# A change to a kernel

A Trainium2 kernel in raw Bass. Each change is traced through the code before it is run; then its result is given, and at the end why.

## The inputs

From the reference program:

~~~python
kernel_name = 'mk_macaron_d4_jaxref_r8_a52e1c'
~~~

The reference program's inputs, by name, type and shape:

~~~text
L0_attn_x: float32 [8, 256, 128]
L0_attn_w_qkv: float32 [128, 384]
L0_attn_w_out: float32 [128, 128]
L0_ffn_wqkv: float32 [2, 128, 1536]
L0_ffn_q_scale: float32 [2, 64]
L0_ffn_k_scale: float32 [2, 64]
L0_ffn_wo: float32 [2, 512, 128]
L0_ffn_ln_g: float32 [2, 128]
L0_ffn_ln_b: float32 [2, 128]
L0_ffn_w1: float32 [2, 128, 682]
L0_ffn_b1: float32 [2, 682]
L0_ffn_w2: float32 [2, 341, 128]
L0_ffn_b2: float32 [2, 128]
L1_attn_w_qkv: float32 [128, 384]
L1_attn_b_qkv: float32 [384]
L1_attn_w_out: float32 [128, 128]
L1_attn_b_out: float32 [128]
L1_ffn_W_fc: float32 [512, 128]
L1_ffn_W_proj: float32 [128, 512]
L2_attn_random_phases: float32 [128]
L2_attn_W_mag: float32 [128, 128]
L2_attn_b_mag: float32 [128]
L2_attn_W_q: float32 [128, 128]
L2_attn_b_q: float32 [128]
L2_attn_ln_g: float32 [512]
L2_attn_ln_b: float32 [512]
L2_attn_W1: float32 [256, 512]
L2_attn_b1: float32 [256]
L2_attn_W2: float32 [128, 256]
L2_attn_b2: float32 [128]
L2_ffn_W: float32 [128, 128]
L2_ffn_b: float32 [128]
L2_ffn_V_r: float32 [128, 32]
L2_ffn_C: float32 [128, 32]
L3_attn_gamma: float32 [128]
L3_attn_w_qkva: float32 [384, 128]
L3_ffn_ln1_g: float32 [128]
L3_ffn_ln1_b: float32 [128]
L3_ffn_ln2_g: float32 [128]
L3_ffn_ln2_b: float32 [128]
L3_ffn_mha_wq: float32 [2, 128, 16, 8]
L3_ffn_mha_bq: float32 [2, 16, 8]
L3_ffn_mha_wk: float32 [2, 128, 16, 8]
L3_ffn_mha_bk: float32 [2, 16, 8]
L3_ffn_mha_wv: float32 [2, 128, 16, 8]
L3_ffn_mha_bv: float32 [2, 16, 8]
L3_ffn_mha_wo: float32 [2, 16, 8, 128]
L3_ffn_mha_bo: float32 [2, 128]
L3_ffn_mha_rw: float32 [128, 2]
L3_ffn_mha_rb: float32 [2]
L3_ffn_ffn_rw: float32 [128, 8]
L3_ffn_ffn_rb: float32 [8]
L3_ffn_fw1: float32 [8, 128, 256]
L3_ffn_fw2: float32 [8, 256, 128]
~~~

## The kernel

This version passes the check below. Parts that the changes do not touch are left out, as marked.

~~~python
from contextlib import ExitStack
import numpy as np
import concourse.bass as bass
from concourse import mybir
F32 = mybir.dt.float32
BF16 = mybir.dt.bfloat16
U32 = mybir.dt.uint32
ALU = mybir.AluOpType
ACT = mybir.ActivationFunctionType
AXX = mybir.AxisListType.X
P = 128
BATCH, SEQ = 8, 256
# ... lines 13 to 24 left out
HEADS, KD = 16, P // 16
# ... lines 26 to 41 left out
CONST, CONST_N = packed([("ident", P), ("center", P), ("mean", P),
# ... lines 43 to 70 left out
        self.eng, self.sem, self.n = eng, sem, 0
# ... lines 72 to 74 left out
    def wait_ge(self):
        self.eng.wait_ge(self.sem, self.n)
# ... lines 77 to 107 left out
        self.ps = ctx.enter_context(nc.psum_tensor("ps", [P, BANKS, BANK], F32))
# ... lines 109 to 151 left out
    def wait_ge(self, eng, flag, n):
        if n > 0:
            eng.wait_ge(flag.sem, flag.at(n))
# ... lines 155 to 166 left out
class Norm(Stage):
# ... lines 168 to 179 left out
    def center(self, c):
        self.k.mm(self.k.ps[:, self.centers[c], :], self.k.K("center"), self.src[:, chunk(c)]).then_inc(self.centered.sem, 1)
# ... lines 182 to 184 left out
    def square(self, eng, c):
        self.wait_ge(eng, self.centered, c + 1)
        self.k.nc.scalar.activation(self.sq[:, chunk(c)], self.k.ps[:, self.centers[c], :], ACT.Square).then_inc(self.squared.sem, 1)
    def invert(self, eng, c):
        k, S, sd = self.k, self.k.nc.scalar, self.sd[:, chunk(c)]
        self.wait_ge(eng, self.summed, c + 1)
        S.activation(sd, k.ps[:, self.means[c], :], ACT.Ln, bias=k.C(self.eps)).then_inc(self.logged.sem, 1)
        self.wait_ge(eng, self.logged, c + 1)
        S.activation(sd, sd, ACT.Exp, scale=-0.5).then_inc(self.inverted.sem, 1)
    def finish(self, eng, ch, c):
        k, x, V, d = self.k, self.k.ps[:, self.centers[c], :], self.k.nc.vector, self.dst[:, chunk(c)]
        self.wait_ge(eng, self.inverted, c + 1)
        if self.scale is None:
            h = V.tensor_tensor(d, x, self.sd[:, chunk(c)], ALU.mult)
        else:
            ch.did(V.scalar_tensor_tensor(d, x, k.C(self.scale), self.sd[:, chunk(c)], ALU.mult, ALU.mult))
            ch.wait_ge()
            h = V.tensor_scalar(d, d, k.C(self.shift), None, ALU.add)
        h.then_inc(self.done.sem, 1)
    def tensor(self, eng, src_ready=None):
        for c in range(NCHUNK + 1):
            if c < NCHUNK:
                if src_ready is not None:
                    src_ready(eng, c)
                self.center(c)
            if c > 0:
                self.mean(eng, c - 1)
    def scalar(self, eng):
        self.k.nc.scalar.preload_act_table_set("natural_log_exp_and_others")
        for c in range(NCHUNK + 1):
            if c < NCHUNK:
                self.square(eng, c)
            if c > 0:
                self.invert(eng, c - 1)
    def vector(self, eng, ch, each=None):
        for c in range(NCHUNK):
            self.finish(eng, ch, c)
            if each is not None and c:
                each(eng, ch, c - 1)
        if each is not None:
            each(eng, ch, NCHUNK - 1)
def shift_scalar(S, src, dst, cs):
    return S.activation(dst[0:64, cs], src[0:64, cs], ACT.Copy)
def shift_vector(V, src, dst, cs):
    dv, sv = seqs(dst[64:P, cs]), seqs(src[64:P, cs])
    V.memset(dv[:, :, 0:1], 0.0)
    return V.tensor_copy(dv[:, :, 1:SEQ], sv[:, :, 0:SEQ - 1])
class L0Norm(Stage):
    def __init__(self, k):
        super().__init__(k, "l0_norm")
        self.arena.take(2 * CHUNK + 4 * 2 * SEQ)
        self.norm = Norm(k, k.X, k.X0, "eps5", self.arena.take(TOKENS), self.arena.take(TOKENS))
    def tensor(self, eng, ch):
        self.norm.tensor(eng)
    def scalar(self, eng, ch):
        n = self.norm
        self.k.nc.scalar.preload_act_table_set("natural_log_exp_and_others")
        n.square(eng, 0)
        n.square(eng, 1)
        n.invert(eng, 0)
        n.square(eng, 2)
        n.invert(eng, 1)
        n.square(eng, 3)
        n.invert(eng, 2)
        n.wait_done(eng, 0)
        self.attend.shift_low(eng, 0)
        n.invert(eng, 3)
    def vector(self, eng, ch):
        n = self.norm
        for x in range(4):
            self.attend.make_table(x)
        n.finish(eng, ch, 0)
        n.wait_done(eng, 0)
        self.attend.shift_high(eng, 0)
# ... lines 259 to 265 stand in the diff
        a = self.arena
        self.l, self.w = l, f"L0f{l}"
        self.H = [a.take(CHUNK) for _ in range(2)]
        self.tabs = [a.take(2 * SEQ).rearrange("p (t s) -> p t s", t=2) for _ in range(4)]
        self.y = [a.take(self.BLOCKS * CHUNK).rearrange("p (i s) -> p i s", i=self.BLOCKS) for _ in range(2)]
        self.prod = [a.take(2 * CHUNK).rearrange("p (t s) -> p t s", t=2) for _ in range(3)]
        self.sq = [a.take(CHUNK) for _ in range(self.BLOCKS)]
        small = self.sq[4].rearrange("p (z x m) -> p z x m", x=4, m=16)
        self.sums, self.norms2, self.trial, self.wide = self.sq[5], small[:, 0], small[:, 1], self.sq[6:8]
        self.va = [a.take(3 * INNER).rearrange("p (x c) -> p x c", x=3) for _ in range(3)]
        self.prob = [a.take(4 * SEQ).rearrange("p (j t s) -> p j t s", j=4, t=2) for _ in range(2)]
        self.probT = [a.take(2 * SEQ).rearrange("p (j t s) -> p j t s", j=2, t=2) for _ in range(4)]
        self.oT = [a.take(4 * SEQ).rearrange("p (j s) -> p j s", j=4) for _ in range(2)]
        self.spare = self.prob[1].rearrange("p j t s -> p (j t s)").rearrange("p (t s) -> p t s", t=2)
        self.rn = [a.take(64).rearrange("p (x m) -> p x m", x=4) for _ in range(2)]
        self.mx, self.negm, self.total, self.rinv = ([a.take(8) for _ in range(2)] for _ in range(4))
        C, N, G = NCHUNK, self.BLOCKS * NCHUNK, self.GROUPS
        self.low_shifted, self.high_shifted = self.sig("low_shifted", C), self.sig("high_shifted", C)
        self.projected, self.squared, self.rotated, self.placed = (self.sig(n, N) for n in ("projected", "squared", "rotated", "placed"))
        self.norm_summed, self.norm_copied, self.columned = (self.sig(n, C) for n in ("norm_summed", "norm_copied", "columned"))
        self.rooted, self.rn_ready, self.mixed = (self.sig(n, k_) for n, k_ in (("rooted", C), ("rn_ready", C), ("mixed", 32 * BATCH)))
        self.clamped, self.logged = self.sig("clamped", C), self.sig("logged", C)
        self.widened, self.spread, self.normed = self.sig("widened", BATCH), self.sig("spread", BATCH), self.sig("normed", G)
        self.valued, self.v_copied = self.sig("valued", self.TILES * C), self.sig("v_copied", self.TILES * C)
        self.half_scored = self.sig("half_scored", G - self.LATE)
        self.scored, self.topped, self.weighed, self.o_copied = (self.sig(n, G) for n in ("scored", "topped", "weighed", "o_copied"))
        self.exped, self.inverted, self.scaled, self.turned, self.turn_copied = (
            self.sig(n, 2 * G) for n in ("exped", "inverted", "scaled", "turned", "turn_copied"))
        self.summed, self.added = self.sig("summed", BATCH), self.sig("added", BATCH)
    def steps(self):
        return range(-6, self.GROUPS + 3)
    def pair_at(self, G):
        return G + 6 if G + 6 < 4 * NCHUNK else None
    def value_at(self, G):
        return G + 3 if 1 <= G + 3 < 2 * BATCH else None
    def normed_at(self, G):
        return (G + 2) // 4 if G % 4 == 2 and 0 <= G + 2 < self.GROUPS else None
    def keyed_at(self, G, b):
        return self.normed_at(G - 1 - b)
    def shifted_at(self, G):
        return (G + 7) // 4 if G % 4 == 1 and (G + 7) // 4 < NCHUNK else None
    def block_bank(self, n):
        return n % 4 if n < self.BLOCKS else 4 + (n // 2 + 1 + n % 2) % 2
    def value_bank(self, v):
        return 4 + (v + 1) % 2
    def prod_at(self, n):
        if n < self.BLOCKS:
            return (self.prod + [self.spare])[n % 4], 2 * ((n - 4) // 2 + 1)
        return self.prod[(n + 1) % 3], 2 * ((n - 3) // 2 + 1)
    def read(self, eng, n):
        self.wait_ge(eng, self.squared, min(n, self.BLOCKS * NCHUNK))
        self.wait_ge(eng, self.rotated, min(n, self.BLOCKS * NCHUNK))
    def batch_at(self, G):
        return (G - 4) // 2 if G >= 4 and G % 2 == 0 else None
    def live(self, G):
        return 0 <= G < self.GROUPS
    def project(self, eng, G, second):
        k, z = self.k, self.pair_at(G)
        n = 2 * z + second
        c, i = n // self.BLOCKS, n % self.BLOCKS
        if i == 0:
            self.wait_ge(eng, self.low_shifted, c + 1)
            self.wait_ge(eng, self.high_shifted, c + 1)
        if n < self.BLOCKS:
            self.read(eng, n - 3)
        else:
            self.read(eng, n - (2 if second else 0))
            self.wait_ge(eng, self.v_copied, z - 2 if second else z - 3)
        k.mm(k.ps[:, self.block_bank(n), :], k.wp(self.w, "qkv")[:, i * P:(i + 1) * P], self.H[c % 2]).then_inc(self.projected.sem, 1)
    def value(self, eng, v):
        k = self.k
        c, at = v // self.TILES, v % self.TILES * P
        if v > 1:
            self.read(eng, 2 * v + 5)
        self.wait_ge(eng, self.v_copied, v - 1)
        k.mm(k.ps[:, self.value_bank(v), :], self.H[c % 2][:, at:at + P], k.wp(self.w, "qkv")[:, 2 * INNER:3 * INNER]).then_inc(self.valued.sem, 1)
    def norm_sums(self, eng, c):
        k = self.k
        self.wait_ge(eng, self.squared, self.BLOCKS * (c + 1))
        self.wait_ge(eng, self.normed, 4 * c)
        for half in range(2):
            for m in range(4):
                o = k.mm(k.ps[32 * m:32 * m + 32, 7, :], k.K("headsum"), self.sq[2 * m + half], start=half == 0, stop=half == 1)
        o.then_inc(self.norm_summed.sem, 1)
    def score(self, eng, G):
        k, mm = self.k, self.k.mm
        b, g, at = G // 2, G % 2, G // 2 % PER * SEQ
        y = self.y[b // PER % 2]
        if G < 2:
            self.wait_ge(eng, self.normed, G + 1)
        if self.r == 0 and G == 0:
            eng.wait_ge(k.ready, 1)
        self.wait_ge(eng, self.exped, 2 * (G - 1 if self.late(G) and self.late(G - 1) else G))
        for js in ((0, 1), (2, 3)) if self.late(G) else ((0, 1, 2, 3),):
            if js == (2, 3):
                o.then_inc(self.half_scored.sem, 1)
                self.wait_ge(eng, self.half_scored, G - self.LATE + 1)
            for x in range(2):
                for w in range(2):
                    for j in js:
                        rows = slice(32 * j, 32 * j + 32)
                        mm(self.scores(G, j)[w * WINDOW:(w + 1) * WINDOW], k.shifted[x][rows], k.local[x][rows, 3 * WINDOW * w:3 * WINDOW * w + SEQ], start=x == 0, stop=False)
            self.wait_ge(eng, self.placed, self.BLOCKS * (b // PER) + 4)
            self.wait_ge(eng, self.normed, G + 1)
            for t in range(2):
                for half in range(2):
                    for w in range(2):
                        q0 = at + t * P + w * WINDOW
                        for j in js:
                            rows = slice(32 * j, 32 * j + 32)
                            kb = y[rows, 4 + 2 * g + half, at:at + SEQ]
                            o = mm(self.scores(G, j)[w * WINDOW:(w + 1) * WINDOW, t * P:(t + 1) * P], y[rows, 2 * g + half, q0:q0 + WINDOW],
                                   self.keys(kb, w) if t else kb[:, 0:P], start=False, stop=half == 1)
        o.then_inc(self.scored.sem, 1)
    def late(self, G):
        return G >= self.LATE
    def scores(self, G, j):
        if self.late(G):
            return self.k.ps[:, 2 * (G % 2) + j % 2, j // 2 * SEQ:(j // 2 + 1) * SEQ]
        return self.k.ps[:, j, 0:SEQ]
    def all_scores(self, G):
        ps = self.k.ps
        if self.late(G):
            return ps[:, 2 * (G % 2):2 * (G % 2) + 2, :].rearrange("p x (y t s) -> p y x t s", y=2, t=2)
        return ps[:, 0:4, 0:SEQ].rearrange("p (y x) (t s) -> p y x t s", y=2, t=2)
    def keys(self, y, w):
        parts = y.rearrange("p (x s) -> p x s", s=WINDOW)
# ... lines 393 to 399 stand in the diff
        k, G, p = self.k, q // 2, q % 2
        self.wait_ge(eng, self.scaled, q + 1)
        bank = self.turn_bank(q)
        if bank != 6:
            self.read(eng, self.BLOCKS * NCHUNK)
            self.wait_ge(eng, self.v_copied, min(G + 4, self.TILES * NCHUNK))
            self.wait_ge(eng, self.turn_copied, q - 1)
        elif p:
            self.wait_ge(eng, self.turn_copied, q)
        else:
            self.wait_ge(eng, self.o_copied, G)
            self.wait_ge(eng, self.added, min((G - 1) // 2, self.OUT_AWAY))
        for j in range(2):
            for t in range(2):
                o = k.nc.tensor.transpose(k.ps[:, bank, (2 * j + t) * P:(2 * j + t + 1) * P], self.prob[G % 2][:, 2 * p + j, t, :], k.K("ident"))
        o.then_inc(self.turned.sem, 1)
    def weigh(self, eng, G):
# ... lines 417 to 422 stand in the diff
            pt = self.probT[(2 * G + p) % 4]
            for x, (t, s0, n) in enumerate(((0, 0, P), (1, 0, WINDOW), (1, WINDOW, WINDOW))):
                for j in range(2):
                    h, at = 4 * g + 2 * p + j, p * SEQ + t * P + s0
                    o = mm(k.ps[L0_DIM * j:L0_DIM * (j + 1), 6, at:at + n], va[:, x, h * L0_DIM:(h + 1) * L0_DIM], pt[:, j, t, s0:s0 + n])
        o.then_inc(self.weighed.sem, 1)
    def sum_heads(self, eng, b):
        k = self.k
        self.wait_ge(eng, self.o_copied, 2 * b + 2 if b >= self.OUT_AWAY else 2 * b + 3)
        if b == self.OUT_AWAY:
            self.wait_ge(eng, self.normed, self.GROUPS)
        elif b > self.OUT_AWAY:
            self.wait_ge(eng, self.added, b)
        for j in range(4):
            o = k.mm(k.ps[:, self.out_bank(b), 0:SEQ], k.wp(self.w, "wo")[:, j * P:(j + 1) * P], self.oT[b % 2][:, j, :], start=j == 0, stop=j == 3)
        o.then_inc(self.summed.sem, 1)
    def tensor(self, eng, ch):
        k, ps = self.k, self.k.ps
        if self.r < DEPTH:
            eng.wait_ge(k.loaded[self.w], 16)
        for G in self.steps():
            c = self.normed_at(G)
            if self.live(G):
                self.score(eng, G)
# ... lines 447 to 458 stand in the diff
                self.norm_sums(eng, c)
            if self.value_at(G) is not None:
                self.value(eng, self.value_at(G))
            if c is not None:
                self.wait_ge(eng, self.norm_copied, c + 1)
                for x in range(4):
                    o = k.nc.tensor.transpose(ps[:, 7, x * P:(x + 1) * P], self.sums[:, x * P:(x + 1) * P], k.K("ident"))
                o.then_inc(self.columned.sem, 1)
            if self.live(G - 1):
# ... lines 468 to 489 stand in the diff
        self.glu.norm.center(c)
    def shift_next(self, eng, c):
        self.wait_ge(eng, self.valued, self.TILES * NCHUNK)
        self.wait_ge(eng, self.rotated, self.BLOCKS * NCHUNK)
        self.wait_ge(eng, self.added, PER * (c + 1))
    def spread_norms(self, eng, c, b):
        k = self.k
        self.wait_ge(eng, self.widened, PER * c + b + 1)
        self.wait_ge(eng, self.clamped, c + 1)
        self.wait_ge(eng, self.normed, 2 * (PER * c + b))
        for g in range(2):
            for t in range(2):
                at, wide = g * SEQ + t * P, (2 * t + g) * P
                o = k.nc.tensor.transpose(k.ps[:, 7, at:at + P], self.wide[b][:, wide:wide + P], k.K("ident"))
        o.then_inc(self.spread.sem, 1)
    def exps(self, eng, G, p):
        k, S = self.k, self.k.nc.scalar
        b, g = G // 2, G % 2
        rn = self.rn[b // PER % 2]
        if p == 0:
            self.wait_ge(eng, self.topped, G + 1)
        self.wait_ge(eng, self.turned, 2 * (G - 2) + p + 1)
        for j in (2 * p, 2 * p + 1):
            for t in range(2):
                at = 2 * j + t
                o = S.activation(self.prob[G % 2][:, j, t, :], self.scores(G, j)[:, t * P:(t + 1) * P], ACT.Exp, bias=self.negm[G % 2][:, at:at + 1],
                                 scale=rn[:, 2 * (b % PER) + t, 4 * g + j:4 * g + j + 1], accum_out=self.total[G % 2][:, at:at + 1])
        o.then_inc(self.exped.sem, 1)
    def square(self, eng, G, second):
        n = 2 * self.pair_at(G) + second
        c, i = n // self.BLOCKS, n % self.BLOCKS
        self.wait_ge(eng, self.rotated, n + 1)
        self.wait_ge(eng, self.norm_summed, c)
        if i >= 4:
            self.wait_ge(eng, self.spread, PER * c)
        self.k.nc.scalar.activation(self.sq[i], self.k.ps[:, self.block_bank(n), :], ACT.Square).then_inc(self.squared.sem, 1)
    def shift_low(self, eng, c):
        self.wait_ge(eng, self.valued, self.TILES * (c - 1))
        shift_scalar(self.k.nc.scalar, self.k.X0[:, chunk(c)], self.H[c % 2], slice(0, CHUNK)).then_inc(self.low_shifted.sem, 1)
    def scalar(self, eng, ch):
        k, ps, S = self.k, self.k.ps, self.k.nc.scalar
        S.preload_act_table_set("natural_log_exp_and_others")
        for G in self.steps():
            c = self.normed_at(G)
            if c is not None:
                self.wait_ge(eng, self.norm_summed, c + 1)
                S.activation(self.sums, ps[:, 7, :], ACT.Copy).then_inc(self.norm_copied.sem, 1)
            if self.live(G):
                self.exps(eng, G, 0)
            if c is not None:
                rn = self.rn[c % 2]
                self.wait_ge(eng, self.clamped, c + 1)
                S.activation(rn, self.norms2, ACT.Ln, bias=k.C("zero")).then_inc(self.logged.sem, 1)
                self.wait_ge(eng, self.logged, c + 1)
                S.activation(rn, rn, ACT.Exp, scale=-0.5).then_inc(self.rooted.sem, 1)
            if self.live(G):
                self.exps(eng, G, 1)
# ... lines 547 to 574 stand in the diff
        i = n % self.BLOCKS
        self.wait_ge(eng, self.projected, n + 1)
        prod, placed = self.prod_at(n)
        self.wait_ge(eng, self.placed, placed)
        x = self.k.ps[:, self.block_bank(n), :].rearrange("p (b s) -> p b s", b=PER).unsqueeze(1).to_broadcast([P, 2, PER, SEQ])
        tab = self.tabs[2 * (i // 4) + i % 2].unsqueeze(2).to_broadcast([P, 2, PER, SEQ])
        self.k.nc.vector.tensor_tensor(prod.rearrange("p t (b s) -> p t b s", b=PER), x, tab, ALU.mult).then_inc(self.rotated.sem, 1)
    def value_copy(self, eng, v):
        b = v // 2
        self.wait_ge(eng, self.valued, v + 1)
        self.wait_ge(eng, self.weighed, 2 * (b - 2))
        self.k.nc.vector.tensor_copy(self.va[b % 3][:, 2 * (v % 2), :], self.k.ps[:, self.value_bank(v), :]).then_inc(self.v_copied.sem, 1)
    def make_table(self, x):
        k, V, half = self.k, self.k.nc.vector, x % 2
        name = "qk"[x // 2]
        tab, col = self.tabs[x], k.C(f"L0_{name}s{self.l}_{half}")
        V.tensor_scalar(tab[:, 0, :], k.K(f"cos_{name}"), col, None, ALU.mult)
        V.tensor_scalar(tab[:, 1, :], k.K(f"sin_{name}"), col, -1.0 if half else 1.0, ALU.mult, ALU.mult)
    def turn_copy(self, eng, q):
        self.wait_ge(eng, self.turned, q + 1)
        self.wait_ge(eng, self.weighed, (q - 4) // 2 + 1)
        self.k.nc.vector.tensor_copy(self.probT[q % 4].rearrange("p j t s -> p (j t s)"), self.k.ps[:, self.turn_bank(q), :]).then_inc(self.turn_copied.sem, 1)
    def invert(self, eng, ch, q):
        G, at = q // 2, q % 2 * 4
        self.wait_ge(eng, self.exped, q + 1)
        self.k.nc.vector.reciprocal(self.rinv[G % 2][:, at:at + 4], self.total[G % 2][:, at:at + 4]).then_inc(self.inverted.sem, 1)
    def shift_high(self, eng, c):
        self.wait_ge(eng, self.valued, self.TILES * (c - 1))
        dv, sv = seqs(self.H[c % 2][64:P, :]), seqs(self.k.X0[64:P, chunk(c)])
        V = self.k.nc.vector
        V.memset(dv[:, :, 0:1], 0.0)
        V.tensor_copy(dv[:, :, 1:SEQ], sv[:, :, 0:SEQ - 1]).then_inc(self.high_shifted.sem, 1)
    def vector(self, eng, ch):
        k, ps, V, l = self.k, self.k.ps, self.k.nc.vector, self.l
        for G in self.steps():
            c = self.normed_at(G)
            if G == -2:
                self.value_copy(eng, 0)
            if self.live(G):
                b, g = G // 2, G % 2
                rq = self.rn[b // PER % 2][:, 2 * (b % PER):2 * (b % PER) + 2, 4 * g:4 * g + 4].rearrange("p t j -> p j t")
                self.wait_ge(eng, self.scored, G + 1)
                ch.did(V.tensor_reduce(self.mx[G % 2].rearrange("p (y x t) -> p y x t", y=2, x=2), self.all_scores(G), AXX, ALU.max))
# ... lines 618 to 623 stand in the diff
                self.wait_ge(eng, self.summed, b + 1)
                V.tensor_tensor(k.X0[:, bs], k.X0[:, bs], ps[:, self.out_bank(b), 0:SEQ], ALU.add).then_inc(self.added.sem, 1)
            if c is not None:
                rows = ps[:, 7, :].rearrange("p (x m d) -> p x m d", x=4, m=4)[:, :, :, 0:4]
                self.wait_ge(eng, self.columned, c + 1)
                V.tensor_scalar(self.norms2.rearrange("p x (m d) -> p x m d", m=4), rows, 1e-24, None, ALU.max).then_inc(self.clamped.sem, 1)
            if self.live(G - 1):
                self.turn_copy(eng, 2 * G - 2)
            if self.value_at(G) is not None:
                self.value_copy(eng, self.value_at(G))
            if self.live(G - 1):
                self.turn_copy(eng, 2 * G - 1)
            if G == self.GROUPS:
                for x in range(2):
                    self.glu.norm.finish(eng, ch, x)
            for x in range(2):
                if self.keyed_at(G, x) is not None:
                    self.norm_keys(eng, self.keyed_at(G, x), x)
            if self.live(G):
                self.invert(eng, ch, 2 * G)
            if self.pair_at(G) is not None:
                self.rotate(eng, G, 0)
            if self.live(G):
                self.invert(eng, ch, 2 * G + 1)
            if c is not None:
                self.refine(eng, ch, c)
            if self.pair_at(G) is not None:
# ... lines 651 to 663 stand in the diff
        self.wait_ge(eng, self.rooted, c + 1)
        ch.did(V.scalar_tensor_tensor(t, s, -0.5, rn, ALU.mult, ALU.mult))
        ch.wait_ge()
        ch.did(V.tensor_tensor(t, t, rn, ALU.mult))
        ch.wait_ge()
        V.scalar_tensor_tensor(rn, t, 1.5, rn, ALU.add, ALU.mult).then_inc(self.rn_ready.sem, 1)
    def norm_keys(self, eng, c, b):
        for g in range(2):
            kb = self.y[c % 2][:, 4 + 2 * g:6 + 2 * g, b * SEQ:(b + 1) * SEQ]
            self.wait_ge(eng, self.spread, PER * c + b + 1)
            self.wait_ge(eng, self.placed, self.BLOCKS * (c + 1))
            sp = self.k.ps[:, 7, g * SEQ:(g + 1) * SEQ].unsqueeze(1).to_broadcast([P, 2, SEQ])
            self.k.nc.vector.tensor_tensor(kb, kb, sp, ALU.mult).then_inc(self.normed.sem, 1)
    def place(self, eng, z):
        G, c, i = self.k.nc.gpsimd, z // 4, 2 * (z % 4)
        first, second = self.prod_at(2 * z)[0], self.prod_at(2 * z + 1)[0]
        y = self.y[c % 2]
        self.wait_ge(eng, self.rotated, 2 * z + 2)
        self.wait_ge(eng, self.scored, 4 * (c - 1) - (z % 2 == 0))
        G.tensor_tensor(y[:, i, :], first[:, 0, :], second[:, 1, :], ALU.add).then_inc(self.placed.sem, 1)
        G.tensor_tensor(y[:, i + 1, :], second[:, 0, :], first[:, 1, :], ALU.add).then_inc(self.placed.sem, 1)
    def scale(self, eng, q):
        G, p = q // 2, q % 2
        pr = self.prob[G % 2][:, 2 * p:2 * p + 2].rearrange("p j t s -> p (j t) s")
        rinv = self.rinv[G % 2][:, 4 * p:4 * p + 4].unsqueeze(2).to_broadcast([P, 4, P])
        self.wait_ge(eng, self.inverted, q + 1)
        self.k.nc.gpsimd.tensor_tensor(pr, pr, rinv, ALU.mult).then_inc(self.scaled.sem, 1)
    def widen(self, eng, c, b):
        self.wait_ge(eng, self.rn_ready, c + 1)
        self.wait_ge(eng, self.norm_summed, c + 1)
        wide = self.wide[b].rearrange("p (t h d) -> p t h d", t=2, d=32)
        rk = self.rn[c % 2][:, 2 * b:2 * b + 2, 8:16].unsqueeze(3).to_broadcast([P, 2, 8, 32])
        self.k.nc.gpsimd.tensor_copy(wide, rk).then_inc(self.widened.sem, 1)
    def sync(self, eng):
        for b in range(BATCH):
            va = self.va[b % 3]
            self.wait_ge(eng, self.v_copied, 2 * b + 2)
            self.wait_ge(eng, self.mixed, 32 * b)
            eng.dma_start(va[0:64, 1, :], va[0:64, 2, :]).then_inc(self.mixed.sem, 16)
            eng.dma_start(va[64:P, 1, :], va[64:P, 0, :]).then_inc(self.mixed.sem, 16)
        self.wait_ge(eng, self.mixed, 32 * BATCH)
    def gpsimd(self, eng, ch):
        for G in self.steps():
            c = self.normed_at(G)
            if c is not None:
                self.widen(eng, c, 0)
            if self.live(G):
                self.scale(eng, 2 * G)
                self.scale(eng, 2 * G + 1)
            if c is not None:
                self.widen(eng, c, 1)
            if self.pair_at(G) is not None:
                self.place(eng, self.pair_at(G))
class L0Glu(Stage):
    attend = None
    def __init__(self, k, l, last):
        super().__init__(k, "l0_glu")
        a = self.arena
        self.l, self.w, self.last = l, f"L0f{l}", last
        self.H2, self.N2 = a.take(TOKENS), a.take(TOKENS)
        self.norm = Norm(k, self.H2, self.N2, "eps5", a.take(TOKENS), a.take(TOKENS), f"L0_lg{l}", f"L0_lb{l}")
        self.g = [a.take(CHUNK) for _ in range(2)]
        self.hh = [a.take(3 * CHUNK) for _ in range(2)]
        self.low_shifted, self.high_shifted = self.sig("low_shifted", NCHUNK), self.sig("high_shifted", NCHUNK)
        self.up, self.gelued, self.gated = (self.sig(n, 3 * NCHUNK) for n in ("up", "gelued", "gated"))
        self.down, self.added = self.sig("down", NCHUNK), self.sig("added", NCHUNK)
    def shift_low(self, c):
        shift_scalar(self.k.nc.scalar, self.k.X0, self.H2, chunk(c)).then_inc(self.low_shifted.sem, 1)
    def shift_high(self, c):
        shift_vector(self.k.nc.vector, self.k.X0, self.H2, chunk(c)).then_inc(self.high_shifted.sem, 1)
# ... lines 734 to 736 left out
    def tensor(self, eng, ch):
        k, ps, mm = self.k, self.k.ps, self.k.mm
# ... lines 739 to 748 left out
        self.norm.center(3)
# ... lines 750 to 760 left out
    def scalar(self, eng, ch):
        k, ps, S = self.k, self.k.ps, self.k.nc.scalar
        self.shift_low(3)
        for c in range(NCHUNK):
            for j, (at, n) in enumerate(HID_BLOCKS):
                u = 3 * c + j
                if u == 2:
                    self.norm.square(eng, 3)
                if u == 3:
                    S.preload_act_table_set("natural_log_exp_and_others")
                    self.norm.invert(eng, 3)
                if u == 8 and self.attend is not None:
                    self.wait_ge(eng, self.added, 1)
                    self.norm.wait_ge(eng, self.norm.centered, 4)
                    self.attend.shift_low(eng, 0)
# ... lines 776 to 779 left out
    def vector(self, eng, ch):
        k, ps, V = self.k, self.k.ps, self.k.nc.vector
        self.shift_high(3)
        self.norm.finish(eng, ch, 2)
        for u in range(3 * NCHUNK + 2):
# ... lines 785 to 791 left out
            if u == 11 and self.attend is not None:
                self.wait_ge(eng, self.added, 1)
                self.attend.shift_high(eng, 0)
# ... lines 795 to 809 left out
class L0Scan(Stage):
    def __init__(self, k):
# ... lines 812 to 814 left out
        self.norm = Norm(k, k.X, self.h, "eps5", a.take(TOKENS), a.take(TOKENS))
# ... lines 816 to 821 left out
        self.weighed, self.out, self.done = self.sig("weighed", 2 * NCHUNK), self.sig("out", NCHUNK), self.sig("done", NCHUNK)
    def tensor(self, eng, ch):
        k, ps, mm = self.k, self.k.ps, self.k.mm
# ... lines 825 to 833 left out
        for n in range(NCHUNK + 1):
            c = n - 1
            if c >= 0:
                self.norm.wait_done(eng, max(c, 2))
                self.wait_ge(eng, self.weighed, 2 * c)
# ... lines 839 to 848 left out
            if c >= 0:
                self.wait_ge(eng, self.weighed, 2 * c + 2)
# ... lines 851 to 857 left out
        k, ps, S = self.k, self.k.ps, self.k.nc.scalar
# ... lines 859 to 866 left out
    def vector(self, eng, ch):
        k, ps, V = self.k, self.k.ps, self.k.nc.vector
# ... lines 869 to 872 left out
        for n in range(NCHUNK + 1):
            c = n - 1
            if c >= 0:
# ... lines 876 to 881 left out
                V.tensor_tensor(k1, cum, ps[:, 4, :], ALU.mult).then_inc(self.weighed.sem, 1)
                V.tensor_tensor(t2, cum, ps[:, 5, :], ALU.mult).then_inc(self.weighed.sem, 1)
# ... lines 884 to 894 left out
        G = self.k.nc.gpsimd
# ... lines 896 to 898 left out
class Spike(Stage):
# ... lines 900 to 904 left out
        self.norm = Norm(k, k.X, self.h, "eps5", a.take(TOKENS), a.take(TOKENS))
# ... lines 906 to 911 left out
    def tensor(self, eng, ch):
        k, ps, mm = self.k, self.k.ps, self.k.mm
        if self.ahead:
            self.norm.center(3)
# ... lines 916 to 942 left out
    def norm_tensor(self, eng, c, i):
# ... lines 944 to 946 left out
        for x, at in enumerate(((1, 4), (2, 4), (3, 2))):
            if (c, i) == at:
# ... lines 949 to 951 left out
                n.center(x)
# ... lines 953 to 964 left out
    def scalar(self, eng, ch):
        k, ps, S = self.k, self.k.ps, self.k.nc.scalar
        if self.ahead:
            self.norm.square(eng, 3)
        else:
            self.norm.scalar(eng)
        for c in range(NCHUNK):
            if self.ahead and c == 1:
                self.norm.invert(eng, 3)
# ... lines 974 to 982 left out
        if self.next is not None:
            for c in range(3):
                self.next.norm.square(eng, c)
                self.next.norm.invert(eng, c)
# ... lines 987 to 1020 left out
class SmallHeads(Stage):
# ... lines 1022 to 1025 left out
    def __init__(self, k, name, group, tag, members, causal):
# ... lines 1027 to 1056 left out
        self.shifted, self.exped, self.selected = self.sig("shifted", H * U), self.sig("exped", H * U), self.sig("selected", self.PAIRS * U)
        self.weighed = self.sig("weighed", self.QUADS * U)
# ... lines 1059 to 1078 left out
        return steps.index(t) if self.next is not None and t in steps else None
# ... lines 1080 to 1107 left out
    def heads_tensor(self, eng):
        k_, ps, mm, T, U = self.k, self.k.ps, self.k.mm, self.k.nc.tensor, self.units
        for s, k, i in self.steps():
# ... lines 1111 to 1168 left out
            if g is not None:
# ... lines 1170 to 1174 left out
                self.wait_ge(eng, self.exped, 2 * g - 1)
# ... lines 1176 to 1182 left out
            if w is not None:
                u, x = w // self.QUADS, w % self.QUADS
                self.wait_ge(eng, *((self.selected, 2 * w + 2) if self.causal else (self.exped, 4 * w + 4)))
# ... lines 1186 to 1197 left out
                o.then_inc(self.weighed.sem, 1)
            c = self.norm_at(s, self.NORM_CENTERS)
            if c is not None:
# ... lines 1201 to 1203 left out
                n.center(c)
            c = self.norm_at(s, self.NORM_MEANS)
            if c is not None:
                self.wait_ge(eng, self.exped, HEADS * U)
                self.next.norm.mean(eng, c)
    def heads_scalar(self, eng):
        k_, ps, S = self.k, self.k.ps, self.k.nc.scalar
        for s, k, i in self.steps():
# ... lines 1212 to 1223 left out
            if i == 7 and self.is_unit(k):
                self.wait_ge(eng, self.valued, k + 1)
                self.wait_ge(eng, self.weighed, self.QUADS * (k - 2))
# ... lines 1227 to 1235 left out
            if g is not None:
                both = SEQ + self.n1
                self.wait_ge(eng, self.weighed, (g - 4) // 2 + 1)
                for e in range(2):
                    self.wait_ge(eng, self.shifted, 2 * g + e + 1)
                    S.activation(self.pt[g % 4][:, e, 0:both], ps[:, self.shifted_bank(2 * g + e), 0:both], ACT.Exp, scale=self.scale).then_inc(self.exped.sem, 1)
            w = self.quad_at(s)
            if w is not None and w % self.QUADS == self.QUADS - 1:
                u = w // self.QUADS
                self.wait_ge(eng, self.weighed, w + 1)
# ... lines 1246 to 1248 left out
            if c is not None:
                self.wait_overlaid(eng)
                self.next.norm.square(eng, c)
            c = self.norm_at(s, self.NORM_INVERTS)
            if c is not None:
                self.wait_overlaid(eng)
                self.next.norm.invert(eng, c)
    def heads_vector(self, eng, ch):
        ps, V = self.k.ps, self.k.nc.vector
# ... lines 1258 to 1289 left out
    def heads_gpsimd(self, eng, ch):
        G, U = self.k.nc.gpsimd, self.units
        for s, k, i in self.steps():
            g = self.pair_at(s)
            if self.causal and g is not None:
                pt = self.pt[g % 4][:, :, 0:3 * P].rearrange("p h (b c) -> p h b c", b=3)[:, :, 0:3:2]
                self.wait_ge(eng, self.exped, 2 * g + 2)
# ... lines 1297 to 1370 left out
        G = self.k.nc.gpsimd
# ... lines 1372 to 1379 left out
class L1Attend(SmallHeads):
# ... lines 1381 to 1383 left out
        self.norm = self.last_norm = Norm(k, k.X, self.h, "eps5", *self.buffer2, means=(1, 3, 5, 1))
    def tensor(self, eng, ch):
        n = self.norm
        if not self.ahead:
            n.center(0)
            n.center(1)
            n.mean(eng, 0)
            n.center(2)
            n.mean(eng, 1)
        n.center(3)
# ... lines 1394 to 1402 left out
    def scalar(self, eng, ch):
        n = self.norm
        if not self.ahead:
            self.k.nc.scalar.preload_act_table_set("natural_log_exp_and_others")
            n.square(eng, 0)
            n.square(eng, 1)
            n.invert(eng, 0)
            n.square(eng, 2)
            n.invert(eng, 1)
        n.square(eng, 3)
        self.bias(eng, 0)
        if not self.ahead:
            n.invert(eng, 2)
        n.invert(eng, 3)
# ... lines 1417 to 1439 left out
class L2Ffn(Stage):
# ... lines 1441 to 1446 left out
        self.norm = Norm(k, k.X, self.h, "eps5", a.take(TOKENS), a.take(TOKENS))
        self.folded, self.fold_copied = self.sig("folded", 1), self.sig("fold_copied", 1)
        self.up, self.copied = self.sig("up", NCHUNK), self.sig("copied", NCHUNK)
    def tensor(self, eng, ch):
        k, ps, mm = self.k, self.k.ps, self.k.mm
# ... lines 1452 to 1454 left out
        if self.ahead:
            self.norm.center(3)
# ... lines 1457 to 1466 left out
    def scalar(self, eng, ch):
        k, ps, S = self.k, self.k.ps, self.k.nc.scalar
        if self.ahead:
            self.norm.square(eng, 3)
# ... lines 1471 to 1473 left out
        if self.ahead:
            self.norm.invert(eng, 3)
# ... lines 1476 to 1503 left out
        self.norm = Norm(k, k.X, self.h, "eps5", *work)
# ... lines 1505 to 1524 left out
        k, ps, mm = self.k, self.k.ps, self.k.mm
# ... lines 1526 to 1571 left out
        S = self.k.nc.scalar
# ... lines 1573 to 1576 left out
        S.activation(cos_out, cos_out, ACT.Sin, bias=self.quarter, scale=-1.0).then_inc(self.sined.sem, 1)
    def scalar(self, eng, ch):
        k, ps, S = self.k, self.k.ps, self.k.nc.scalar
# ... lines 1580 to 1647 left out
        k, ps, V = self.k, self.k.ps, self.k.nc.vector
# ... lines 1649 to 1712 left out
        G = self.k.nc.gpsimd
# ... lines 1714 to 1735 left out
        self.norm = Norm(k, k.X, self.h, "eps5", self.sq, self.sd)
# ... lines 1737 to 1742 left out
        k, ps, mm = self.k, self.k.ps, self.k.mm
# ... lines 1744 to 1755 left out
        k, ps, S = self.k, self.k.ps, self.k.nc.scalar
# ... lines 1757 to 1770 left out
        k, ps, V = self.k, self.k.ps, self.k.nc.vector
# ... lines 1772 to 1796 left out
class Router:
    def __init__(self, stage, n, lo, e, probs, rep, mean, small):
        self.s, self.n, self.lo, self.e, self.probs, self.rep, self.mean, self.small = stage, n, lo, e, probs, rep, mean, small
        self.meaned, self.summed, self.shifted, self.exped = (stage.sig(x, 1) for x in ("route_meaned", "route_summed", "route_shifted", "route_exped"))
# ... lines 1801 to 1806 left out
    def scalar(self, eng):
        self.s.wait_ge(eng, self.shifted, 1)
        self.s.k.nc.scalar.activation(self.probs, self.probs, ACT.Exp).then_inc(self.exped.sem, 1)
# ... lines 1810 to 1813 left out
    def vector(self, eng, ch):
# ... lines 1815 to 1830 left out
        s.wait_ge(eng, self.exped, 1)
# ... lines 1832 to 1837 left out
class L3Attend(SmallHeads):
# ... lines 1839 to 1843 left out
        self.norm = self.last_norm = Norm(k, k.X0, self.h, "eps6", *work, "ln1_g", "ln1_b", means=(1, 5, 1, 3))
# ... lines 1845 to 1852 left out
    def tensor(self, eng, ch):
        f, n = self.first, self.norm
        f.center(0)
        f.center(1)
        f.mean(eng, 0)
        f.center(2)
        f.mean(eng, 1)
        f.wait_done(eng, 0)
        n.center(0)
        f.center(3)
# ... lines 1863 to 1865 left out
        n.center(1)
# ... lines 1867 to 1871 left out
        n.center(2)
        n.mean(eng, 1)
        f.wait_done(eng, 3)
        n.center(3)
# ... lines 1876 to 1883 left out
    def scalar(self, eng, ch):
        f, n = self.first, self.norm
        self.k.nc.scalar.preload_act_table_set("natural_log_exp_and_others")
        f.square(eng, 0)
        f.square(eng, 1)
        f.invert(eng, 0)
        f.square(eng, 2)
        f.invert(eng, 1)
        n.square(eng, 0)
        f.square(eng, 3)
        n.invert(eng, 0)
        f.invert(eng, 2)
        self.bias(eng, 0)
        n.square(eng, 1)
        f.invert(eng, 3)
        n.invert(eng, 1)
        n.square(eng, 2)
        n.invert(eng, 2)
        n.square(eng, 3)
        n.invert(eng, 3)
# ... lines 1904 to 1951 left out
class L3Experts(Stage):
# ... lines 1953 to 1958 left out
        self.norm = Norm(k, k.X0, self.n2, "eps6", *work, "ln2_g", "ln2_b")
# ... lines 1960 to 1975 left out
    def tensor(self, eng, ch):
        k, ps, mm = self.k, self.k.ps, self.k.mm
        self.norm.center(3)
# ... lines 1979 to 1999 left out
    def scalar(self, eng, ch):
        k, ps, S = self.k, self.k.ps, self.k.nc.scalar
        self.norm.square(eng, 3)
        self.norm.invert(eng, 3)
# ... lines 2004 to 2009 left out
        k, ps, V = self.k, self.k.ps, self.k.nc.vector
# ... lines 2011 to 2019 left out
        earlier = k.K("earlier").rearrange("p (e f) -> p e f", e=E)
# ... lines 2021 to 2081 left out
def l0_ffn(k):
    out = [L0Norm(k)]
    for l in range(DEPTH):
        out += [L0Attend(k, l), L0Glu(k, l, l == DEPTH - 1)]
        out[-3].attend, out[-2].glu = out[-2], out[-1]
# ... lines 2087 to 2165 left out
def constants():
# ... lines 2167 to 2169 left out
    c["center"] = eye - 1.0 / P
# ... lines 2171 to 2176 left out
        own, before = np.where(key > inside + 32 * x, MASKED, 0.0), np.where(key < inside + 32 * x, MASKED, 0.0)
# ... lines 2178 to 2217 left out
def layout(a):
# ... lines 2219 to 2245 left out
    weighed = np.arange(P).reshape(2, 2, 4, KD).transpose(0, 2, 1, 3).reshape(P)
    w, bq = a["L1_attn_w_qkv"], a["L1_attn_b_qkv"]
    g["L1a"] = [by_feature(w[:, :P]), by_feature(w[:, P:2 * P]), w[:, 2 * P:], a["L1_attn_w_out"][weighed]]
    col["qL1_0"], col["kL1_0"], col["vL1_0"] = by_feature(bq[None, :P])[0], by_feature(bq[None, P:2 * P])[0], bq[2 * P:][weighed]
# ... lines 2250 to 2262 left out
    for m in range(M_EXPERTS):
        col[f"qL3_{m}"] = by_feature(a["L3_ffn_mha_bq"][m][None])[0]
        col[f"kL3_{m}"] = by_feature(a["L3_ffn_mha_bk"][m][None])[0]
        col[f"vL3_{m}"] = a["L3_ffn_mha_bv"][m].reshape(P)[weighed]
    col["bo0"], col["bo1"] = a["L3_ffn_mha_bo"]
    perm = lambda w_: w_.reshape(M_EXPERTS, P, P)
    g["L3m"] = [np.concatenate([by_feature(m) for m in perm(a["L3_ffn_mha_wq"])], 1),
                np.concatenate([by_feature(m) for m in perm(a["L3_ffn_mha_wk"])], 1),
                np.concatenate(list(perm(a["L3_ffn_mha_wv"])), 1), np.concatenate([m[weighed] for m in perm(a["L3_ffn_mha_wo"])], 1),
# ... lines 2272 to 2298 left out
~~~

## The check

Each version is built for the chip and then run in the instruction-level simulator with its race detector on. The run must end, and the outputs must be finite and agree with the reference within bounds. A version can fail by a data race, a semaphore race, a deadlock, NaN or inf, wrong values, a read of memory that it has not written, or a refusal by the build. The simulator fills memory that was never written with NaN and refuses most reads of bytes that still belong to an earlier tile.

## Change 1, to the kernel above

~~~diff
--- before.py
+++ after.py
@@ -259,7 +259,7 @@
         for c in range(1, NCHUNK):
             n.finish(eng, ch, c)
 class L0Attend(Stage):
-    GROUPS, BLOCKS, TILES, OUT_AWAY, LATE = 2 * BATCH, 8, 4, 5, 10
+    GROUPS, BLOCKS, TILES, OUT_AWAY, LATE, LAST = 2 * BATCH, 8, 4, 5, 10, 13
     glu = None
     def __init__(self, k, l):
         super().__init__(k, "l0_attend")
@@ -393,7 +393,13 @@
         return parts[:, 2:4] if w else parts[:, 2:0:-1]
     def turn_bank(self, q):
         G = q // 2 + 1
+        if G >= self.LAST:
+            return 4 + (G + q) % 2
         return 4 + (G + 1) % 2 if q % 2 and G >= self.LATE else 6
+    def weighed_at(self, G):
+        if G < self.LAST:
+            return G - 1 if self.live(G - 1) else None
+        return G - 2 if self.LAST <= G - 1 and self.live(G - 2) else None
     def out_bank(self, b):
         return 7 if b >= self.OUT_AWAY else 6
     def turn(self, eng, q):
@@ -417,6 +423,7 @@
         k, mm = self.k, self.k.mm
         b, g = G // 2, G % 2
         self.wait_ge(eng, self.turn_copied, 2 * G + 2)
+        self.wait_ge(eng, self.o_copied, G)
         self.wait_ge(eng, self.mixed, 32 * (b + 1))
         va = self.va[b % 3]
         for p in range(2):
@@ -447,12 +454,13 @@
             for x in range(2):
                 if self.keyed_at(G, x) is not None:
                     self.spread_norms(eng, self.keyed_at(G, x), x)
-            if G == self.GROUPS:
-                self.center(eng, 1)
+            if G >= self.LAST and self.weighed_at(G) is not None:
+                self.weigh(eng, self.weighed_at(G))
             if self.batch_at(G) is not None:
                 self.sum_heads(eng, self.batch_at(G))
             if G == self.GROUPS:
                 self.glu.norm.mean(eng, 0)
+                self.center(eng, 1)
             if G == -2:
                 self.value(eng, 0)
             if c is not None:
@@ -468,22 +476,23 @@
                 self.turn(eng, 2 * G - 2)
             if self.pair_at(G) is not None:
                 self.project(eng, G, 0)
-            if G == self.GROUPS:
-                self.center(eng, 2)
             if self.live(G - 1):
                 self.turn(eng, 2 * G - 1)
             if self.pair_at(G) is not None:
                 self.project(eng, G, 1)
             if G == self.GROUPS:
                 self.glu.norm.mean(eng, 1)
-            if self.live(G - 1):
-                self.weigh(eng, G - 1)
+                self.wait_ge(eng, self.turn_copied, 2 * self.GROUPS - 1)
+                self.center(eng, 2)
+            if G < self.LAST and self.weighed_at(G) is not None:
+                self.weigh(eng, self.weighed_at(G))
             if G == self.GROUPS - 1:
                 self.center(eng, 0)
-            if G == self.GROUPS:
+            if G == self.GROUPS + 1:
+                self.wait_ge(eng, self.turn_copied, 2 * self.GROUPS)
                 self.glu.norm.mean(eng, 2)
     def center(self, eng, c):
-        self.wait_ge(eng, self.exped, 2 * self.GROUPS)
+        self.wait_ge(eng, self.exped, 2 * self.GROUPS if c else 2 * self.GROUPS - 2)
         self.read(eng, self.BLOCKS * NCHUNK)
         self.wait_ge(eng, self.v_copied, self.TILES * NCHUNK)
         self.glu.wait_shifted(eng, c)
@@ -547,28 +556,26 @@
             if self.pair_at(G) is not None:
                 self.square(eng, G, 0)
             if G == self.GROUPS:
+                self.glu.norm.invert(eng, 0)
                 self.glu.norm.square(eng, 1)
-                self.glu.norm.invert(eng, 0)
-                self.glu.norm.square(eng, 2)
-                self.glu.norm.invert(eng, 1)
-            if self.live(G - 1):
-                b, g = (G - 1) // 2, (G - 1) % 2
-                self.wait_ge(eng, self.weighed, G)
+            x = self.weighed_at(G)
+            if x is not None:
+                b, g = x // 2, x % 2
+                self.wait_ge(eng, self.weighed, x + 1)
                 self.wait_ge(eng, self.summed, b - 1)
                 S.activation(self.oT[b % 2][:, 2 * g:2 * g + 2, :], ps[:, 6, :].rearrange("p (j s) -> p j s", j=2), ACT.Copy).then_inc(self.o_copied.sem, 1)
             if self.pair_at(G) is not None:
                 self.square(eng, G, 1)
             if self.shifted_at(G) is not None:
                 self.shift_low(eng, self.shifted_at(G))
-            if G == self.GROUPS - 2:
-                for c in range(2):
-                    self.shift_next(eng, c)
-                    self.glu.shift_low(c)
+            if self.LAST <= G < self.GROUPS:
+                self.shift_next(eng, G - self.LAST)
+                self.glu.shift_low(G - self.LAST)
             if G == self.GROUPS - 1:
-                self.shift_next(eng, 2)
-                self.glu.shift_low(2)
                 self.glu.norm.square(eng, 0)
-            if G == self.GROUPS:
+            if G == self.GROUPS + 1:
+                self.glu.norm.square(eng, 2)
+                self.glu.norm.invert(eng, 1)
                 self.glu.norm.invert(eng, 2)
     def rotate(self, eng, G, second):
         n = 2 * self.pair_at(G) + second
@@ -618,6 +625,9 @@
                 ch.wait_ge()
                 V.scalar_tensor_tensor(self.negm[G % 2].rearrange("p (j t) -> p j t", t=2), self.mx[G % 2].rearrange("p (j t) -> p j t", t=2), -1.0, rq,
                                        ALU.mult, ALU.mult).then_inc(self.topped.sem, 1)
+            if self.LAST <= G < self.GROUPS:
+                self.shift_next(eng, G - self.LAST)
+                self.glu.shift_high(G - self.LAST)
             b = self.batch_at(G)
             if b is not None:
                 bs = slice(b * SEQ, (b + 1) * SEQ)
@@ -651,13 +661,6 @@
                 self.rotate(eng, G, 1)
             if self.shifted_at(G) is not None:
                 self.shift_high(eng, self.shifted_at(G))
-            if G == self.GROUPS - 2:
-                for x in range(2):
-                    self.shift_next(eng, x)
-                    self.glu.shift_high(x)
-            if G == self.GROUPS - 1:
-                self.shift_next(eng, 2)
-                self.glu.shift_high(2)
         self.wait_ge(eng, self.rn_ready, NCHUNK)
     def refine(self, eng, ch, c):
         V, rn, s, t = self.k.nc.vector, self.rn[c % 2], self.norms2, self.trial
~~~

### Trace

1. Hunks in order.
   - `LAST=13` is added.
   - `turn_bank` puts q≥24 in PSUM banks 4/5, and `weighed_at` is new.
   - `weigh` gains a wait on `o_copied`.
   - PE order: for G≥13 weigh moves ahead of `sum_heads`. `mean(0)` now precedes `center(1)`. `center(2)` moves after turn 31 with a `turn_copied` 31 wait. `mean(2)` moves to step 17 with a `turn_copied` 32 wait.
   - `center(0)` waits for `exped` 30 instead of 32.
   - Scalar: the glu squares and inverts are reordered, and the oT copy follows `weighed_at`.
   - Glu shifts go one chunk per step at G=13, 14, 15 on both engines, and the old vector shifts are removed.

2. Turn banks by hand, from `4 + (G + q) % 2` with G=q//2+1. For q=24..31 they are 5, 4, 4, 5, 5, 4, 4, 5. The preceding odd turns are q=21 in bank 4 and q=23 in bank 5.
   - Question: the wait is `turn_copied, q - 1`, which covers copies up to q-2. Yet q=24 reuses the bank of 23, q=26 that of 25, q=28 that of 27 and q=30 that of 29. Is copy q-1 ordered?
   - Turn 24 runs at PE step 13. `weigh(11)` at step 12 already waited `turn_copied` ≥ 2*11+2 = 24, which covers copy 23.
   - Turn 26 runs at step 14, after `weigh(12)`, which waits for 26. Turn 28 comes after `weigh(13)` (28), and turn 30 after `weigh(14)` (30).
   - Odd turns 25, 27, 29 and 31 last shared a bank with 21, 24, 25/26 and 27/28. Their waits for 24, 26, 28 and 30 cover those. All eight are closed by explicit semaphores.

3. Other users of banks 4/5 are projections and values. The non-6 branch waits on `read(32)` and `v_copied` min(12+4,16)=16. Late scores use 2*(G%2)+j%2, so banks 0..3. Nothing else is there.

4. `weighed_at`: step 12 gives 11, step 13 gives None (13 <= 12 is false), steps 14..17 give 12..15, and step 18 gives None. Each group is weighed once and in order. `steps()` ends at 18, so 15 is reached.

5. Bank 6 without the turn's waits. `weigh(12)` writes bank 6 with `o_copied` ≥ 12, so copy 11 is done. The last turn there is q=22, whose copy is covered by `turn_copied` 26. `sum_heads(4)` used bank 6 at step 12, and turn 22 waited `added` min(5,5)=5. `weigh(13)` needs `o_copied` 13, supplied by the scalar copy of x=12 at step 14. `weigh(15)` needs 15, from x=14 at step 16. Later sums (b≥5) use bank 7, serialized by `added` b.

6. probT: `turn_copy(28)` at vector step 15 waits `weighed` (24//2)+1 = 13, which `weigh(12)` supplies at PE step 14. `turn_copy(30)` waits 14, from `weigh(13)` at step 15. Slots q%4 are read before reuse, with no cycle.

7. oT: the copy of x=12 (b=6) writes oT[0] after `summed` 5, the sum of b=4. The copy of x=14 (b=7) writes oT[1] after `summed` 6, issued at PE step 14. `sum_heads(5)` at 14 needs `o_copied` 12, available since scalar step 12. `sum_heads(6)` at 16 needs 14, from x=13 at step 15. `sum_heads(7)` at 18 needs 16, from x=15 at step 17.

8. Shifts: `G - self.LAST` gives chunks 0, 1, 2 at steps 13, 14, 15, with `added` 2, 4, 6. b=5 is added at vector step 14, before the vector's own shift at 15, so the vector does not wait on its own future. X0 columns of later batches are disjoint. If the two arenas overlay from the start, H2 (2048 columns) lies over H and tabs[0:2]. `valued` 16 and `rotated` 32 cover their readers, and the last rotate is at step 9. Doing this one step earlier is therefore harmless.

9. Norm scratch under the same overlay: y[0] is 3072..7168 and y[1] is 7168..11264. glu sq is 4096..6144, and sd starts at 6144. Can sd chunk 2 (7168..7680) hit y[1] while score(15) reads it? `invert(2)` follows `center(2)`, which comes after `exped` 32, hence after score 15. sq chunk 0, written at scalar step 15, and sd chunks 0/1 fall in y[0], last read by score(11). Those bytes are free.

10. `center(0)` after `exped` 30: groups 0..14 have been read, and only group 15's scores, in banks 2 and 3, are live. The defaults of `centers` and `means` are left out. The added waits are consistent with centers 0, 2, 4 and means 1, 3, 5: `turn_copied` 31 frees bank 4 (q=30) for `center(2)`, and 32 frees bank 5 (q=31) for `mean(2)`. `center(0)` and `mean(0)` would then touch banks 0/1, which group 14 released. `center(1)` waits `exped` 32 before bank 2, and `mean(1)` in bank 3 follows it. The printed lines do not prove this map, but nothing printed contradicts it.

11. Deadlock walk.
    - Step 15: PE `center(0)` needs `exped` 30 and shift 0, both earlier. Scalar `square(0)` follows it.
    - Step 16: PE does `weigh(14)`, `sum_heads(6)`, `mean(0)` (needs square 0), `center(1)`, turns 30/31, `mean(1)` (needs square 1), then waits for `turn_copied` 31. Scalar does `invert(0)` after `mean(0)`, `square(1)` after `center(1)`, then the oT copy with `weighed` 15, already issued. These interlock forward only.
    - Vector step 16 does turn copies 30 and 31, then `finish(0)` and `finish(1)`. `finish(1)` needs `invert(1)`, now at scalar step 17.
    - Does scalar 17 need the vector beyond that point? It first copies x=15 with `weighed` 16. PE `weigh(15)` wants `turn_copied` 32, which precedes the finishes in the vector. Then come `square(2)` after `center(2)`, `invert(1)` after `mean(1)`, and `invert(2)` after `mean(2)`, which needs `square(2)`. No cycle.

12. Counters: the squares run 0, 1, 2 and the inverts 0, 1, 2, so count waits still name the right chunk. The weigh removed from step 16 had protected `mean(2)`; it now runs at step 17, still ahead of `mean(2)`, and the explicit 32 wait repeats its wait. The shared oT copy is one legal PSUM-to-SBUF activation, and no new operand form appears.

13. Weighing: the riskiest access is turn 26 into bank 4, whose own wait is one short. It is closed by `self.wait_ge(eng, self.turn_copied, 2 * G + 2)` in `weigh(12)`, issued earlier on the PE. The remaining doubt is the hidden bank map and `exped` 30. The forecast is a pass.

Verdict before the run: it passes the check (chance of passing: 85 in 100).

### Result

The version passed the check.

## Why change 1 passed

A near version failed with a data race:

~~~text
PsumBankConflict: PSUM bank conflict (core 0): DVE READ(ps) and the earlier PE WRITE(ps) both use PSUM bank 4, partitions 0-31, and nothing orders them: the earlier instruction is PE instruction #1240 and engine DVE is only synchronized with PE instructions through #1239.
Prior Instruction I-2457 :  PE Matmult wait:S[high_shifted]>=7 out=[dt.float32@ps_set+2048:[[4096, 128], [1, 512]]] in=[dt.float32@arena_set+1024:[[29440, 128], [1, 512]], dt.float32@const_set+128:[[2536, 128], [1, 128]]] start_tensor_calc=True stop_tensor_calc=True tile_size=(128, 128) tile_position=(0, 0)  update:S[norm_centered]++1
[cut]
~~~

From that version to this one (the hunks that bear on the fault; 6 others are left out):

~~~diff
--- before.py
+++ after.py
@@ -480,6 +477,4 @@
             if self.pair_at(G) is not None:
                 self.project(eng, G, 0)
-            if G == self.GROUPS:
-                self.center(eng, 2)
             if self.live(G - 1):
                 self.turn(eng, 2 * G - 1)
@@ -488,12 +483,15 @@
             if G == self.GROUPS:
                 self.glu.norm.mean(eng, 1)
+                self.wait_ge(eng, self.turn_copied, 2 * self.GROUPS - 1)
+                self.center(eng, 2)
             if G < self.LAST and self.weighed_at(G) is not None:
                 self.weigh(eng, self.weighed_at(G))
             if G == self.GROUPS - 1:
                 self.center(eng, 0)
-            if G == self.GROUPS:
+            if G == self.GROUPS + 1:
+                self.wait_ge(eng, self.turn_copied, 2 * self.GROUPS)
                 self.glu.norm.mean(eng, 2)
     def center(self, eng, c):
-        self.wait_ge(eng, self.exped, 2 * self.GROUPS)
+        self.wait_ge(eng, self.exped, 2 * self.GROUPS if c else 2 * self.GROUPS - 2)
         self.read(eng, self.BLOCKS * NCHUNK)
         self.wait_ge(eng, self.v_copied, self.TILES * NCHUNK)
~~~

The riskiest new access is `center(2)`. The new `turn_bank` puts turn 30 in bank 4, 4 + (16+30)%2, and chunk 2's center matmul writes the whole of that bank. This version issues the center after turn 31, behind `self.wait_ge(eng, self.turn_copied, 2 * self.GROUPS - 1)`. That is 31 copies, so `turn_copy(30)` has read the bank. Turn 31 is in bank 5, and `mean(2)` has its own wait for 32.

The near version called `self.center(eng, 2)` between turns 30 and 31 with no such wait. Its message names a PE matmul to `ps_set+2048`, bank 4 at 512 floats a bank. Its inputs are `arena_set+1024`, chunk 2 of the source, and `const_set+128`, and it increments `norm_centered`. The DVE read is not printed in full. It is likely `turn_copy(30)`, which waits for turn 30, and DVE is synchronized through #1239, just before the center at #1240.

The message decides the case: a bank used by two engines must be ordered. The Trainium skill's PSUM rule agrees, by bank and quadrant. In the kernel before the change the same center position was safe, because even turns used bank 6. Bank 4's last turn, 29, was already copied: turn 30 waited for `o_copied` 15, which followed `weigh(14)` and its `turn_copied` 30.

On a chip. No chip run of this version is shown, and a pass in the simulator leaves that open.

The trace in hindsight. The forecast was right. Step 10 decided it: 31 copies free bank 4 from turn 30 before `center(2)`, and 32 free bank 5 before `mean(2)`. One sentence of step 3 was false: after projections, values and late scores it says of banks 4 and 5 "Nothing else is there", yet chunk 2's center matmul writes bank 4, as step 10 supposes and the near message shows. The other steps hold. Step 10 inferred the centers and means map while its defining lines were left out. The near message confirms bank 4 for chunk 2's center, and the other entries of the map stay unprinted. Step 9 assumed that both stages' arenas overlay from the start. Step 13 ranked turn 26 as riskiest. Its closing line holds, since `weigh(12)` waits for 26 copies. The pass settles the doubt about `exped` 30 for the simulator only.

To carry over. When a change moves a PSUM result to another bank, list every later writer of that bank on the producing engine, other stages' matmuls included, and check that each waits for the copy that reads the moved result.
